# A change to a kernel

A Trainium2 kernel in raw Bass. Each change is traced through the code before it is run; then its result is given, and at the end why.

## The inputs

From the reference program:

~~~python
kernel_name = 'mk_decoder_postln_d1_seqx_r8_cbb2b7'
~~~

The reference program's inputs, by name, type and shape:

~~~text
x: float32 [32, 128, 128]
ctx_1024: float32 [32, 128, 128]
mask_Bx1xSxS2_bk1: bool [32, 1, 128, 128]
L0_attn_w_in: float32 [812, 128]
L0_attn_w_out: float32 [128, 256]
L0_attn_dt_bias: float32 [4]
L0_attn_D: float32 [4]
L0_xattn_Wq: float32 [128, 128]
L0_xattn_bq: float32 [128]
L0_xattn_Wk: float32 [128, 128]
L0_xattn_bk: float32 [128]
L0_xattn_Wv: float32 [128, 128]
L0_xattn_bv: float32 [128]
L0_xattn_Wo: float32 [128, 128]
L0_xattn_bo: float32 [128]
L0_ffn_gate_w: float32 [16, 128]
L0_ffn_gate_bias: float32 [16]
L0_ffn_Wg: float32 [16, 64, 128]
L0_ffn_Wu: float32 [16, 64, 128]
L0_ffn_Wd: float32 [16, 128, 64]
L0_ffn_Ws_g: float32 [128, 128]
L0_ffn_Ws_u: float32 [128, 128]
L0_ffn_Ws_d: float32 [128, 128]
~~~

## The kernel

This version passes the check below. Parts that the changes do not touch are left out, as marked.

~~~python
import math
from contextlib import ExitStack
import concourse.bass as bass
from concourse import mybir
F32 = mybir.dt.float32
F32R = mybir.dt.float32r
BF16 = mybir.dt.bfloat16
U8 = mybir.dt.uint8
ALU = mybir.AluOpType
ACT = mybir.ActivationFunctionType
AX_X = mybir.AxisListType.X
P = 128
NSEQ = 32
GS = 4
NG = NSEQ // GS
GT = GS * P
# ... lines 17 to 19 left out
ROT = 32
PLAIN = P - ROT
# ... lines 22 to 42 left out
        self.sem = ctx.enter_context(nc.semaphore(name))
# ... lines 44 to 46 left out
    def at(self, g, k=0):
        return (g * self.n + (2 * self.n + k + 1)) * self.by
class DmaSem:
    def __init__(self, ctx, nc, name, dmas=1):
        self.sem = [ctx.enter_context(nc.semaphore(f"{name}{k}")) for k in range(2)]
# ... lines 52 to 55 left out
    def at(self, g, par):
        return g * (self.step // 2) + self.step * (4 - par) // 2
def pairs(eng, group):
    with eng.Fori(0, NG // 2 - 1) as i:
        group(2 * i, 0, 2)
        group(2 * i + 1, 1, 2)
    group(NG - 2, 0, 1)
    group(NG - 1, 1, 0)
def ahead(eng, group):
    with eng.Fori(0, NG // 2 - 2) as i:
        group(2 * i, 0, 4)
        group(2 * i + 1, 1, 4)
    for left in range(3, -1, -1):
        group(NG - 1 - left, (NG - 1 - left) % 2, left)
def bc(ap, shape):
    return ap.to_broadcast(shape)
def residual_dve(dve, g, bank, other, normed, done, passed, res, stats, mv, times=1.0):
    residual_sum(dve, g, bank, other, normed, done, res, times)
    statistics(dve, g, done, passed, res, stats, mv)
def residual_sum(dve, g, bank, other, normed, done, res, times=1.0):
    dve.wait_ge(normed.sem, normed.at(g - 1, 3))
    dve.scalar_tensor_tensor(res[:, :, :], other, times, bank[:, :].rearrange("p (b d) -> p b d", b=GS), ALU.mult, ALU.add)\
# ... lines 78 to 86 left out
def normalise_pool(pool, g, res_ready, done, res, mv, rstd, norm_c, out, out_free=None):
    pool.wait_ge(res_ready.sem, res_ready.at(g, 2 * GS))
    pool.tensor_tensor(rstd[:, :], mv[:, :, 1], norm_c[:, 0, :], ALU.add).then_inc(done.sem, 1)
# ... lines 90 to 95 left out
    pool.tensor_tensor(out, res[:, :, :], bc(rstd[:, :, None], [P, GS, P]), ALU.mult).then_inc(done.sem, 1)
# ... lines 97 to 101 left out
def projection_tensors(ctx, nc, t):
    def sb(name, shape, dt=F32):
        return ctx.enter_context(nc.sbuf_tensor(name, shape, dt))
    def sem(name, n=1):
# ... lines 106 to 122 left out
    a.mm = sem("q_mm"), sem("k_mm")
# ... lines 124 to 127 left out
def context_hi(act, a, g, par):
    act.wait_ge(a.d_c.sem[par], a.d_c.at(g, par))
    act.wait_ge(a.mm[1].sem, a.mm[1].at(g - 1))
    act.activation(a.c_hl[:, 0, :], a.cin[:, par, :], ACT.Copy).then_inc(a.a_c.sem, 1)
def x1T_hi(act, a, g, bank):
    act.wait_ge(a.p_x.sem, a.p_x.at(g))
    act.wait_ge(a.mm[0].sem, a.mm[0].at(g - 1))
    act.activation(a.xT_hl[:, 0, :], bank[:, :], ACT.Copy).then_inc(a.a_x.sem, 1)
# ... lines 136 to 138 left out
def x1T_lo(dve, a, g, bank):
    dve.wait_ge(a.a_x.sem, a.a_x.at(g))
    dve.tensor_tensor(a.xT_hl[:, 1, :], bank[:, :], a.xT_hl[:, 0, :].bitcast(F32), ALU.subtract).then_inc(a.v_x.sem, 1)
def part_first(act, a, g, par, which, bank):
    act.wait_ge(a.mm[which].sem, a.mm[which].at(g))
    act.wait_ge(a.stored[which].sem[1 - par], a.stored[which].at(g - 1, 1 - par))
    act.activation(a.part[which][:, 0, :], bank[:, :], ACT.Identity, bias=a.bqk[:, which:which + 1]).then_inc(a.act[which].sem, 1)
def part_second(act, a, g, which):
    act.wait_ge(a.dve[which].sem, a.dve[which].at(g))
    act.activation(a.part[which][:, AT[which][1], :], a.rest[:, which, :], ACT.Copy).then_inc(a.act[which].sem, 1)
def part_rest(dve, a, g, which, bank):
    dve.wait_ge(a.third[which].sem, a.third[which].at(g - 1))
    dve.wait_ge(a.act[which].sem, a.act[which].at(g, 0))
    dve.scalar_tensor_tensor(a.rest[:, which, :], bank[:, :], a.bqk[:, which:which + 1], a.part[which][:, 0, :],
                             ALU.add, ALU.subtract).then_inc(a.dve[which].sem, 1)
# ... lines 154 to 157 left out
def transpose_x1(pe, a, t, src, bank):
    for b in range(GS):
        mm = pe.transpose(bank[:, b * P:(b + 1) * P], src[:, b, :], t["ident32"][:, :])
    mm.then_inc(a.p_x.sem, 1)
def project(pe, a, g, which, bank):
    src, ready = ((a.xT_hl, a.v_x), (a.c_hl, a.v_c))[which]
    pe.wait_ge(ready.sem, ready.at(g))
    for n, (w, v) in enumerate(((0, 0), (0, 1), (1, 0))):
        mm = pe.matmul(bank[:, :], a.wqk_hl[:, which, w, :], src[:, v, :], start=(n == 0), stop=(n == 2))
    mm.then_inc(a.mm[which].sem, 1)
def project_v(pe, t, a, par, bank):
    for b in range(GS):
        mm = pe.matmul(bank[:, b * P:(b + 1) * P], a.cin[:, par, b * P:(b + 1) * P], t["w_v"][:, :], start=True, stop=True)
# ... lines 171 to 177 left out
    for half in range(2):
# ... lines 179 to 189 left out
def mixer_output(pe, t, g, bank):
    pe.wait_ge(t["y_gated"].sem, t["y_gated"].at(g, 1))
    pe.wait_ge(t["x1_res"].sem, t["x1_res"].at(g - 1, 0))
    for b in range(GS):
        for k in range(2):
            mm = pe.matmul(bank[:, b * P:(b + 1) * P], t["y"][:, k, b * P:(b + 1) * P], t["w_out"][:, k, :],
                           start=(k == 0), stop=(k == 1))
    mm.then_inc(t["out_mm"].sem, 1)
def mixer(nc, t, d, psum, a):
    with ExitStack() as ctx:
        def sb(name, shape, dt=F32):
            return ctx.enter_context(nc.sbuf_tensor(name, shape, dt))
        def sem(name, n=1, by=1):
# ... lines 203 to 211 left out
        phase, sine_table = sb("phase", [P, 1]), sb("sine_table", [P, 1])
# ... lines 213 to 234 left out
        s_feat = sem("feat_mm", 6)
        s_hiz = sem("feat_act", 4)
# ... lines 237 to 239 left out
        s_sums, s_summed = (ctx.enter_context(nc.semaphore(n)) for n in ("sums_mm", "sums_copied"))
# ... lines 241 to 246 left out
        s_exp = sem("expo_ready", GS * HEADS)
        s_xg, s_w = sem("xg_ready", 4), sem("w_ready", 2)
        s_prev = [sem(f"prev_loaded{q}", 1, 32) for q in range(2)]
        sp_passed = ctx.enter_context(nc.semaphore("mixer_sp_passed"))
        s_later = ctx.enter_context(nc.semaphore("later_shares"))
        s_mix = sem("mix_ready", GS)
        s_y = sem("y_mm", GS)
        s_yg, s_o, s_x = t["y_gated"], t["out_mm"], t["x_in"]
        c_rot = sb("c_rot", [P, 2, 2, GT])
        act_passed = ctx.enter_context(nc.semaphore("mixer_act_passed"))
        dve_passed = ctx.enter_context(nc.semaphore("mixer_dve_passed"))
        P0, P1, PX0, PX1, GA, GB, PY0, PY1 = psum
        pair = t["pair"]
        HALVES = (slice(0, NSEQ // 2), slice(NSEQ // 2, NSEQ))
        def angles(act, g):
            for k in range(2):
# ... lines 263 to 272 stand in the diff
                act.activation(trig[:, k, :], frac[:, k, :], ACT.Sin, scale=TWO_PI).then_inc(s_trig.sem, 1)
        def split_hi(act, g, par):
            act.wait_ge(s_y.sem, s_y.at(g - 2, 3))
            act.sem_inc(act_passed, 1)
            act.activation(xhl[:, par, 0], xT[:, bass.ds(g * GS, GS), :], ACT.Copy).then_inc(s_hi.sem, 1)
        def steps_of(pool, g):
            pool.wait_ge(s_theta.sem, s_theta.at(g - 1, 1))
            for cs in range(2):
                pool.tensor_tensor(turns[:, :, :, cs, :],
                                   bc(th[:, bass.ds(g * GS, GS), None, :], [P, GS, HEADS, ROT]),
                                   bc(half_dt[:, bass.ds(g * GS, GS), :, None], [P, GS, HEADS, ROT]),
                                   ALU.mult).then_inc(s_turns.sem, 1)
        def fractions(dve, g):
            dve.wait_ge(s_ang.sem, s_ang.at(g, 1))
            dve.wait_ge(s_prod.sem, s_prod.at(g - 1, 3))
            dve.tensor_scalar(whole[:, :, :], ang[:, :, :], ROUND, -ROUND, ALU.add, ALU.add).then_inc(s_whole.sem, 2)
            dve.wait_ge(s_whole.sem, s_whole.at(g, 1))
            dve.wait_ge(s_trig.sem, s_trig.at(g - 1, 1))
            dve.tensor_tensor(frac[:, :, :], ang[:, :, :], whole[:, :, :], ALU.subtract).then_inc(s_frac.sem, 2)
        def split_lo(dve, g, par):
            dve.wait_ge(s_hi.sem, s_hi.at(g))
            dve.tensor_tensor(xhl[:, par, 1], xT[:, bass.ds(g * GS, GS), :], xhl[:, par, 0].bitcast(F32),
                              ALU.subtract)\
                .then_inc(s_lo.sem, 1)
        def theta(pe, g):
            pe.wait_ge(s_turns.sem, s_turns.at(g, 1))
            for k in range(2):
                pe.wait_ge(s_prod.sem, s_prod.at(g - 1, 6 + k))
                for b in range(GS):
                    mm = pe.matmul((P0, P1)[k][:, b * P:(b + 1) * P],
# ... lines 303 to 314 stand in the diff
                    mm = pe.matmul(bank[0:m, :], w[:, i, :], xhl[:, par, v], start=(n == 0), stop=(n == 2))
                mm.then_inc(s_feat.sem, 1)
        def exponents(pool, half):
            dec = decay[:, HALVES[half], :]
            pool.tensor_tensor(dec, dec, soft[:, HALVES[half], 0:4], ALU.mult).then_inc(s_coef, 1)
        def coefficients(pool, half):
            seqs, dt = HALVES[half], soft[:, HALVES[half], 0:4]
            pool.tensor_tensor(gamma[:, seqs, :], gate[:, seqs, :], dt, ALU.mult).then_inc(s_share, 1)
            pool.wait_ge(s_share, 3 * half + 1)
            pool.tensor_tensor(ngate[:, seqs, :], dt, gamma[:, seqs, :], ALU.subtract).then_inc(s_share, 1)
        def sums(pe, half, bank):
            dec = decay[:, HALVES[half], :].rearrange("p b h -> p (b h)")
            pe.wait_ge(s_coef, half + 1)
            pe.matmul(bank[64 * half:64 * half + 64, 0:P], dec, upto[:, :], start=True, stop=True)
            pe.matmul(bank[:, P:P + 64], upto[:, :], dec, start=True, stop=True).then_inc(s_sums, 1)
        def sums_out(act, half, bank):
            rows_of = slice(64 * half, 64 * half + 64)
            act.wait_ge(s_sums, half + 1)
            act.activation(sum_rows[rows_of, :], bank[rows_of, 0:P], ACT.Copy).then_inc(s_summed, 1)
            act.activation(upto_s[:, HALVES[half], :].rearrange("p b h -> p (b h)"), bank[:, P:P + 64], ACT.Copy, scale=-1.0)\
                .then_inc(s_summed, 1)
        def store_sums(sp, half):
            rows_of = slice(64 * half, 64 * half + 64)
            sp.wait_ge(s_summed, 2 * half + 1)
# ... lines 339 to 355 left out
        def alphas(act, half):
            act.wait_ge(s_coef, half + 1)
            act.activation(alpha[:, HALVES[half], :], decay[:, HALVES[half], :], ACT.Exp).then_inc(s_alpha, 1)
        def betas(pool, half):
            seqs = HALVES[half]
            pool.wait_ge(s_alpha, half + 1)
            pool.wait_ge(s_share, 3 * half + 2)
            pool.tensor_tensor(beta[:, seqs, :], ngate[:, seqs, :], alpha[:, seqs, :], ALU.mult).then_inc(s_share, 1)
        flat = t["x1"][:, :, :].rearrange("p b d -> p (b d)")
        begun = [0]
        def view(*shape):
            at, size = begun[0], math.prod(shape)
            begun[0] += size
            assert begun[0] <= NSEQ * P, begun
            names = "abc"[:len(shape)]
            return flat[:, at:at + size].rearrange(f"p ({' '.join(names)}) -> p {' '.join(names)}", **dict(zip(names, shape)))
        w_in, w_dx32 = view(O_S + SMALL), view(D_INNER)
        dt_bias, d_skip, scratch = view(2 * HEADS), view(HEADS), view(P)
        small = view(NSEQ, SMALL)
# ... lines 375 to 381 stand in the diff
        s_act = ctx.enter_context(nc.semaphore("small_act"))
        s_dve = ctx.enter_context(nc.semaphore("small_dve"))
        s_pool = ctx.enter_context(nc.semaphore("mixer_consts"))
        s_wl = ctx.enter_context(nc.semaphore("mixer_weights"))
        s_win = ctx.enter_context(nc.semaphore("w_in_loaded"))
        def first_sp(sp):
            sp.dma_start(w_in[:, :], d["w_inT"]).then_inc(s_win, 16)
            for g in range(NG):
                sp.dma_start(xT[:, g * GS:(g + 1) * GS, :], d["xT"][:, g * GT:(g + 1) * GT]
                             .rearrange("p (b t) -> p b t", t=P)).then_inc(s_xt[g], 16)
            for dst, src in ((wqk[:, 0, :], d["Wq"]), (wqk[:, 1, :], d["Wk"]), (t["w_v"][:, :], d["Wv"]), (t["w_o"][:, :], d["Wo"]),
                             (a.bqk[:, 0:1], d["bq"].rearrange("(p o) -> p o", o=1)),
                             (a.bqk[:, 1:2], d["bk"].rearrange("(p o) -> p o", o=1)),
                             (t["b_v"][:, :], d["bv"].partition_broadcast(P)), (t["b_o"][:, :], d["bo"].partition_broadcast(P))):
                sp.dma_start(dst, src).then_inc(s_att, 16)
            sp.dma_start(a.cin[:, :, :], d["ctxT"][:, 0:2 * GT].rearrange("p (g t) -> p g t", t=GT)).then_inc(s_att, 16)
# ... lines 398 to 405 left out
        def first_pool(pool):
# ... lines 407 to 424 left out
                               pattern=[[1, P]], channel_multiplier=-1)
            pool.wait_ge(s_dve, DONE[0])
            exponents(pool, 0)
            steps_of(pool, 0)
            coefficients(pool, 0)
            betas(pool, 0)
            pool.wait_ge(s_dve, DONE[1])
            exponents(pool, 1)
        def first_pe(pe):
            for s in (s_theta, s_feat, s_xx, s_g, s_y, s_o):
                s.prime(pe)
            pe.wait_ge(s_win, 16)
            for g in range(NG):
                pe.wait_ge(s_xt[g], 16)
                if g >= 2:
                    pe.wait_ge(s_ev, g - 1)
# ... lines 441 to 452 stand in the diff
                s.prime(act)
            act.wait_ge(s_xt[0], 16)
            split_hi(act, 0, 0)
            for half, seqs in enumerate(HALVES):
                for g in range(half * NG // 2, (half + 1) * NG // 2):
                    act.wait_ge(s_mm, g + 1)
                    act.activation(small[:, g * GS:(g + 1) * GS, :], psum[g % 2][:, 0:GS * SMALL], ACT.Copy).then_inc(s_ev, 1)
                act.wait_ge(s_ev, (half + 1) * NG // 2)
                act.activation(th[:, seqs, :], small[:, seqs, 12:SMALL], ACT.Tanh).then_inc(s_act, 1)
                act.activation(ngate[:, seqs, :], small[:, seqs, 8:12], ACT.Exp, scale=-1.0).then_inc(s_act, 1)
                act.wait_ge(s_dve, BIASED[half])
# ... lines 464 to 474 stand in the diff
                steps[0] += 1
                ins.then_inc(s_dve, 1)
                dve.wait_ge(s_dve, steps[0])
            for s in (s_lo, s_prod, s_xg, s_mix, s_yg, s_whole, s_frac):
                s.prime(dve)
            dve.memset(prev[0:1, :, :], 0.0)
            dve.memset(shares[:, 1], 0.0)
            for h in range(2):
                dve.memset(phase[64 * h:64 * h + 32, :], 0.25)
                dve.memset(phase[64 * h + 32:64 * h + 64, :], 0.0)
            link(dve.memset(dt_bias[:, HEADS:], 0.0))
            split_lo(dve, 0, 0)
            dve.wait_ge(s_win, 16)
            dve.wait_ge(s_wl, 48)
            link(dve.tensor_tensor(w_dx32[:, :].rearrange("p (h e) -> p h e", h=HEADS),
                                   w_in[:, O_X:O_X + D_INNER].rearrange("p (h e) -> p h e", h=HEADS),
                                   bc(d_skip[:, :, None], [P, HEADS, HD]), ALU.mult))
            parts = [(w_feat[:, :, c, :].rearrange("p v (h r) -> p v h r", h=4), bc(w_in[:, None, o:o + ROT], [P, 4, ROT]))
                     for c, o in ((0, O_B), (1, O_C))]
            parts += [(w_feat[:, :, c, 0:PLAIN], w_in[:, o + ROT:o + P]) for c, o in ((2, O_B), (3, O_C))]
            parts += [(w_z[:, :, :], w_in[:, O_Z:O_Z + D_INNER]), (w_x[:, :, :], w_in[:, O_X:O_X + D_INNER]),
                      (w_dx[:, :, :], w_dx32[:, :])]
            for w, src in parts:
                dve.tensor_copy(w[:, 0], src).then_inc(s_dve, 1)
            steps[0] += len(parts)
            dve.wait_ge(s_dve, steps[0])
# ... lines 501 to 506 stand in the diff
                link(dve.tensor_tensor(u, small[:, seqs, 0:8], bc(dt_bias[:, None, :], [P, NSEQ // 2, 8]), ALU.add))
                assert steps[0] == BIASED[half], steps
                dve.wait_ge(s_act, 4 * half + 2)
                link(dve.tensor_scalar(gate[:, seqs, :], ngate[:, seqs, :], 1.0, None, ALU.add))
                link(dve.reciprocal(gate[:, seqs, :], gate[:, seqs, :]))
                dve.wait_ge(s_act, 4 * half + 4)
                link(dve.tensor_scalar(s, e, 2.0, None, ALU.add))
                link(dve.reciprocal(q, s))
                link(dve.tensor_tensor(s, e, q, ALU.mult))
                link(dve.tensor_tensor(p, s, s, ALU.mult))
                link(dve.tensor_scalar(q, p, 1.0 / 13, None, ALU.mult))
                for k in range(5, 0, -1):
                    link(dve.scalar_tensor_tensor(q, q, 1.0 / (2 * k + 1), p, ALU.add, ALU.mult))
                link(dve.scalar_tensor_tensor(q, q, 1.0, s, ALU.add, ALU.mult))
                link(dve.tensor_scalar(p, u, 0.0, None, ALU.max))
                link(dve.scalar_tensor_tensor(u, q, 2.0, p, ALU.mult, ALU.add))
                link(dve.tensor_scalar(half_dt[:, seqs, :], soft[:, seqs, 0:4], 0.5, None, ALU.mult))
                link(dve.tensor_scalar(decay[:, seqs, :], soft[:, seqs, 4:8], -1.0, -A_FLOOR, ALU.mult, ALU.min))
                assert steps[0] == DONE[half], steps
# ... lines 526 to 532 left out
        plain = sb("plain", [PLAIN, 2, 2, 2, GT], F32R)
        tz = sb("tz", [P, 2, 2, GT])
# ... lines 535 to 575 left out
                    sp.wait_ge(a.ones, 1)
                    sp.wait_ge(a.stored[1].sem[0], a.stored[1].at(0, 0))
                    stack(sp, a, 0, 0, 1, a.first[1])
                    store_parts(sp, a, 0, 0, 0)
                    stack(sp, a, 0, 1, 1, a.first[1])
                    sp.wait_ge(a.stored[0].sem[0], a.stored[0].at(0, 0))
                    stack(sp, a, 0, 0, 0, a.first[0])
            load_prev(0, 0)
            pairs(sp, group)
        @block.scalar
        def _(act):
            first_act(act)
            for s in (a.a_c, a.a_x, *a.act):
                s.prime(act)
            def plain_hi(g, par):
                for k in range(2):
# ... lines 592 to 602 stand in the diff
                for b in range(GS):
                    if b < GS - 1:
                        expos(act, g, b + 1)
                    elif left:
                        expos(act, g + 1, 0)
                    if left and b == 0:
                        angles(act, g + 1)
                    if not left and b == 0:
                        x1T_hi(act, a, 0, P0)
                        part_first(act, a, 0, 0, 1, P1)
                    if not left and b == 1:
                        part_second(act, a, 0, 1)
                        context_hi(act, a, 1, 1)
                        part_first(act, a, 0, 0, 0, P0)
                    if not left and b == 2:
                        part_second(act, a, 0, 0)
                        part_first(act, a, 1, 1, 1, P1)
                    if not left and b == 3:
                        x1T_hi(act, a, 1, P0)
                        part_second(act, a, 1, 1)
                    if left and b == 1:
                        sines(act, g + 1)
                    if left and b == 2:
                        plain_hi(g + 1, 1 - par)
                if left:
# ... lines 628 to 635 stand in the diff
        def _(pool):
            first_pool(pool)
            for s in (s_x1, *a.third):
                s.prime(pool)
            def inputs_of(g, q):
                pool.wait_ge(s_xg.sem, s_xg.at(g, 2 * q + 1))
                pool.wait_ge(s_prev[q].sem, s_prev[q].at(g))
                w = w_tok[:, 2 * q:2 * q + 2, :]
                pool.tensor_tensor(w, w, prev[:, :, :], ALU.add).then_inc(s_w.sem, 1)
            def normalise(g):
                normalise_pool(pool, g, s_res, s_x1, res, mv, rstd, norm_c, x1[:, bass.ds(g * GS, GS), :])
            def group(g, par, left):
                if not left:
                    part_third(pool, a, 0, 1)
                if left:
                    causal(pool, g + 1, 0)
                inputs_of(g, 1)
                if left:
                    for b in range(1, GS):
                        causal(pool, g + 1, b)
                    if left == 2:
                        steps_of(pool, g + 2)
                else:
                    part_third(pool, a, 0, 0)
                if left:
                    if left == 1:
                        pool.memset(a.first[1][:, :, :].bitcast(F32), TWO_ONES).then_inc(a.ones, 1)
                    inputs_of(g + 1, 0)
                    if left == 2:
                        pool.wait_ge(s_frac.sem, s_frac.at(g + 2, 1))
                        normalise(g)
                if not left:
# ... lines 668 to 677 stand in the diff
            pairs(pool, group)
        @block.vector
        def _(dve):
# ... lines 681 to 703 stand in the diff
                                  (PX0, PX1)[q][:, :].rearrange("p (b h e) -> p (b h) e", b=2, h=HEADS),
                                  bc(shares[:, s, bass.ds(g * GS + 2 * q, 2), :].rearrange("p b h -> p (b h)")[:, :, None],
                                     [P, 2 * HEADS, HD]), ALU.mult).then_inc(s_xg.sem, 1)
            def later_of(g, q):
                dve.wait_ge(s_xx.sem, s_xx.at(g, q))
                dve.wait_ge(s_prev[1 - q].sem, s_prev[1 - q].at(g - 1 + q))
                scaled(g, q, 1, xnext[:, :, :])
            def own_of(g, q):
                dve.wait_ge(s_y.sem, s_y.at(g - 1, 2 * q + 1))
                scaled(g, q, 0, w_tok[:, 2 * q:2 * q + 2, :])
            def group(g, par, left):
                if left:
                    split_lo(dve, g + 1, 1 - par)
                for b in range(GS):
                    if b == 1:
# ... lines 719 to 724 left out
                    dve.tensor_tensor(mix[:, b % 2, :, :].rearrange("p (k j) t -> p j k t", j=2),
                                      pair[:, :, 0:2 * P].rearrange("p j (k t) -> p j k t", k=2),
                                      expo[:, b % 2, :, :].rearrange("p (k j) t -> p j k t", j=2), ALU.mult).then_inc(s_mix.sem, 1)
                    if left and b == 0:
                        fractions(dve, g + 1)
                    if not left and b == 0:
                        x1T_lo(dve, a, 0, P0)
                        part_rest(dve, a, 0, 1, P1)
                    if not left and b == 1:
                        context_lo(dve, a, 1, 1)
                        part_rest(dve, a, 0, 0, P0)
                    if not left and b == 3:
                        part_rest(dve, a, 1, 1, P1)
                    if left and b == 1:
                        rotate(g + 1, 1 - par)
                    if left and b == 2:
                        plain_lo(g + 1, 1 - par)
                dve.wait_ge(s_y.sem, s_y.at(g, 3))
                dve.wait_ge(s_o.sem, s_o.at(g - 1))
                dve.wait_ge(s_prod.sem, s_prod.at(g, 7))
                for k in range(2):
                    dve.scalar_tensor_tensor(y[:, k, :], tz[:, 1, k, :], 0.5, (PY0, PY1)[k][:, :], ALU.mult, ALU.mult)\
                        .then_inc(s_yg.sem, 1)
                if not left:
                    x1T_lo(dve, a, 1, P0)
                    dve.wait_ge(s_o.sem, s_o.at(g))
                    dve.wait_ge(s_x.sem[par], s_x.at(g, par))
                    residual_sum(dve, g, PY1, xres[par][:, :, :], s_x1, s_res, res)
                if left:
                    gates(g + 1)
                    later_of(g + 1, 0)
                    own_of(g + 1, 0)
                    if left == 1:
                        context_lo(dve, a, 0, 0)
# ... lines 759 to 767 stand in the diff
            pairs(dve, group)
        @block.tensor
        def _(pe):
            first_pe(pe)
            for s in (a.p_x, a.p_v, *a.mm):
                s.prime(pe)
            def tokens(g, par, q):
                bank = (PX0, PX1)[q]
                pe.wait_ge(s_xg.sem, s_xg.at(g - 1, 2 * q + 1))
                if q == 1:
                    pe.wait_ge(s_res.sem, s_res.at(g - 1, 0))
                for b in range(2):
                    for n, (a, v) in enumerate(((0, 0), (0, 1), (1, 0))):
                        mm = pe.matmul(bank[:, b * D_INNER:(b + 1) * D_INNER], xhl[:, par, a, 2 * q + b, :],
                                       w_x[:, v, :], start=(n == 0), stop=(n == 2))
                mm.then_inc(s_xx.sem, 1)
            def scores(g, par, b):
                pe.wait_ge(s_mix.sem, s_mix.at(g, b - 1))
                tok = slice(b * P, (b + 1) * P)
                for n, (a, v) in enumerate(((0, 0), (0, 1), (1, 0))):
                    for bank in (GA, GB):
                        pe.matmul(bank[:, 0:2 * P], plain[:, par, 0, a, tok], bc(plain[:, par, 1, v, None, tok], [PLAIN, 2, P]),
                                  start=(n == 0), stop=False, skip_group_check=True)
                for k in range(2):
                    for j, bank in enumerate((GA, GB)):
                        rows = slice(64 * j, 64 * j + 64)
                        mm = pe.matmul(bank[:, k * P:(k + 1) * P], b_rot[rows, par, k, tok], c_rot[rows, par, k, tok],
# ... lines 795 to 800 left out
            def skip(g, par):
                for k in range(2):
                    pe.wait_ge(s_yg.sem, s_yg.at(g - 1, k))
                    for n, (a, v) in enumerate(((0, 0), (0, 1), (1, 0))):
                        pe.matmul((PY0, PY1)[k][:, :], w_dx[:, a, k * P:(k + 1) * P], xhl[:, par, v],
                                  start=(n == 0), stop=False, skip_group_check=True)
            def back(g, b):
                pe.wait_ge(s_mix.sem, s_mix.at(g, b))
                pe.wait_ge(s_w.sem, s_w.at(g, b // 2))
                for h in range(HEADS):
                    mm = pe.matmul((PY0, PY1)[h // 2][64 * (h % 2):64 * (h % 2) + 64, b * P:(b + 1) * P],
# ... lines 812 to 814 left out
            def group(g, par, left):
# ... lines 816 to 818 left out
                if not left:
                    pe.wait_ge(s_prod.sem, s_prod.at(g, 7))
                    pe.wait_ge(s_x1.sem, s_x1.at(0, 3))
                    transpose_x1(pe, a, t, x1[:, 0:GS, :], P0)
                    project(pe, a, 0, 1, P1)
                for b in range(1, GS):
# ... lines 825 to 828 left out
                    if left and b < 3:
                        features(pe, g + 1, 1 - par, (2 * b - 2, 2 * b - 1))
                    if not left and b == 1:
                        project(pe, a, 0, 0, P0)
                    if not left and b == 2:
                        pe.wait_ge(a.dve[1].sem, a.dve[1].at(0))
                        project(pe, a, 1, 1, P1)
                if not left:
                    pe.wait_ge(a.dve[0].sem, a.dve[0].at(0))
                    transpose_x1(pe, a, t, x1[:, GS:2 * GS, :], P0)
                if left:
                    features(pe, g + 1, 1 - par, (4, 5))
                back(g, GS - 1)
                if left:
                    tokens(g + 1, 1 - par, 0)
                if left:
                    first_scores(g + 1, 1 - par)
                    mixer_output(pe, t, g, PX1)
                else:
                    project_v(pe, t, a, 0, GA)
# ... lines 849 to 855 stand in the diff
def attention(nc, t, d, psum, a, e):
    NROW = NP * XD
    UNITS = 4
    DIAG = P + XD
    with ExitStack() as ctx:
        def sb(name, shape, dt=F32):
            return ctx.enter_context(nc.sbuf_tensor(name, shape, dt))
        def sem(name, n=1, by=1):
            return Sem(ctx, nc, name, n, by)
        def raw(name):
            return ctx.enter_context(nc.semaphore(name))
        w_v, w_o, b_v, b_o, cin = t["w_v"], t["w_o"], t["b_v"], t["b_o"], a.cin
        neg_i = a.neg_i
        zeros = sb("zeros", [P, P])
        ones_s = sb("ones_s", [P, GS * UNITS, 2, 16])
        pick_s = sb("pick_s", [P, GS, P])
# ... lines 872 to 910 left out
        def _(sp):
# ... lines 912 to 942 left out
            sp.wait_ge(x1_out.sem, x1_out.at(NG - 1, 3))
            ahead(sp, group)
            sp.wait_ge(p_v.sem, p_v.at(NG - 1))
# ... lines 946 to 948 left out
            sp.wait_ge(p_t.sem, p_t.at(NG - 2, 4 * GS - 1))
# ... lines 950 to 952 left out
        def _(pool):
# ... lines 954 to 967 left out
            def biased(g):
                pool.wait_ge(v_res.sem, v_res.at(g - 1, 0))
                pool.tensor_tensor(xb[:, :, :], x1[:, bass.ds(g * GS, GS), :], bc(b_o[:, None, :], [P, GS, P]), ALU.add)\
# ... lines 971 to 1012 left out
            normalise_pool(pool, NG - 1, t["x1_res"], x1_out, res, mv, rstd, norm_c, x1[:, NSEQ - GS:, :])
            pool.wait_ge(x1_out.sem, x1_out.at(NG - 1, 3))
# ... lines 1015 to 1020 left out
        def _(act):
            for s in (a_exp, a_mt, a_ctx, *d_m, *d_ms, e.a_x, e.a_l, e.a_c, e.a_f, e.d_stored):
                s.prime(act)
            def exps(g, b, p):
                for n in (2 * p, 2 * p + 1):
                    act.wait_ge(p_t.sem, p_t.at(g, 4 * b + n))
                    act.wait_ge(p_u.sem, p_u.at(g, b - 2))
                    act.activation(prob[:, b % 2, ORDER[n], :, :], (TT0, TT1)[n % 2][:, :], ACT.Exp, scale=XD ** -0.5)\
                        .then_inc(a_exp.sem, 1)
            def store_max(g, par, half):
# ... lines 1031 to 1033 left out
                act.activation(nmT[:, tok], PO[:, :].bitcast(BF16)[0:48, tok], ACT.Copy).then_inc(a_mt.sem, 1)
# ... lines 1035 to 1045 left out
            def context(g):
                act.wait_ge(p_u.sem, p_u.at(g, GS - 1))
                act.wait_ge(p_o.sem, p_o.at(g - 1))
                act.activation(ctxT[:, :, :].rearrange("p b t -> p (b t)"), U0[:, :], ACT.Copy).then_inc(a_ctx.sem, 1)
            def group(g, par, left):
# ... lines 1051 to 1055 left out
                if not left:
                    act.wait_ge(e.steps, PREPARED)
# ... lines 1058 to 1091 left out
            for b in range(GS):
                act.activation(mask[:, 1, b, :, :].rearrange("p k t -> p (k t)"),
                               mask8[:, 1, b * KINDS * P:(b + 1) * KINDS * P], ACT.Copy).then_inc(g_mask.sem, 1)
# ... lines 1095 to 1100 left out
        def _(dve):
# ... lines 1102 to 1104 left out
            def values(g, par, bank=PF):
                dve.wait_ge(p_v.sem, p_v.at(g))
                dve.wait_ge(p_u.sem, p_u.at(g - 2, GS - 1))
                for b in range(GS):
                    dst = v_d[:, par, b, :].rearrange("p (i c) -> p i c", i=UNITS)[:, :, 0:P]\
                        .rearrange("p i (c e) -> p i c e", e=4 * XD)[:, :, :, 0:XD]
                    dve.tensor_tensor(dst, bank[:, b * P:(b + 1) * P].rearrange("p (c i e) -> p i c e", c=4, i=4),
                                      b_v[:, :].rearrange("p (c i e) -> p i c e", c=4, i=4), ALU.add).then_inc(v_v.sem, 1)
# ... lines 1113 to 1126 left out
            def split_maxima(g, half):
# ... lines 1128 to 1132 left out
                dve.scalar_tensor_tensor(part(0), of(nmax), 1.0, of(nmax), ALU.mult, ALU.max).then_inc(v_split.sem, 1)
# ... lines 1134 to 1136 left out
                dve.scalar_tensor_tensor(part(1), of(nrest), 1.0, of(nrest), ALU.mult, ALU.max).then_inc(v_split.sem, 1)
                dve.wait_ge(v_split.sem, v_split.at(g, 4 * half + 2))
                dve.scalar_tensor_tensor(part(2), of(nrest), 1.0, part(1), ALU.mult, ALU.subtract).then_inc(v_split.sem, 1)
# ... lines 1140 to 1142 left out
            def norm(g):
# ... lines 1144 to 1146 left out
                dve.tensor_tensor(flat, flat, U1[:, :], ALU.mult).then_inc(v_norm.sem, 1)
# ... lines 1148 to 1173 left out
            def group(g, par, left):
                if not left:
                    dve.wait_ge(e.steps, PREPARED)
# ... lines 1177 to 1207 left out
            statistics(dve, NG - 1, t["x1_res"], dve_passed, res, stats, mv)
            head(0, 0, 4)
            dve.wait_ge(x1_out.sem, x1_out.at(NG - 1, 3))
            ahead(dve, group)
        @block.tensor
        def _(pe):
# ... lines 1214 to 1232 left out
            def masked(banks, par, b, kind):
                for ver in range(2):
                    for j in range(2):
                        rows, half = slice(64 * j, 64 * j + 64), (j + ver) % 2
                        pe.matmul(banks[j][:, :].rearrange("p (i h k) -> p i h k", i=4, h=2)[:, :, half, :],
                                  mask[rows, par, b, kind + ver, :], bc(neg_i[rows, None, 64 * j:64 * j + 64], [64, 4, 64]),
                                  start=(ver == 0), stop=False, skip_group_check=True)
            def products(banks, left_stack, right_stack, k, par, b, p, done):
                half, tok = b // 2, slice(b % 2 * P, b % 2 * P + P)
                for i in range(4):
                    for j in range(2):
                        row, c0 = unit_rows(2 * j + p)
                        mm = pe.matmul(banks[j][:, i * P:(i + 1) * P], left_stack[par][row:row + k, half, c0 + i, tok],
# ... lines 1246 to 1292 left out
            def max_rows(g, half, freed):
                pe.wait_ge(v_split.sem, v_split.at(g, 4 * half + 3))
                pe.wait_ge(*freed)
# ... lines 1296 to 1309 left out
            def group(g, par, left):
                if not left:
                    pe.wait_ge(e.steps, PREPARED)
# ... lines 1313 to 1354 left out
            def first_scores(b, p):
                banks = ((SS0, SS1), (TT0, TT1))[p]
# ... lines 1357 to 1359 left out
                masked(banks, 0, b, 2)
                products(banks, q_stack, k_stack, NROW, 0, b, p, p_s)
# ... lines 1362 to 1366 left out
            max_rows(0, 0, (t["x1_res"].sem, t["x1_res"].at(NG - 1, 0)))
# ... lines 1368 to 1376 left out
            for g in range(NG):
                group(g, g % 2, NG - 1 - g)
class ExpertState:
    pass
def expert_tensors(ctx, nc, t, psum, a):
    def sb(name, shape, dt=F32):
        return ctx.enter_context(nc.sbuf_tensor(name, shape, dt))
    def sem(name, n=1):
# ... lines 1385 to 1395 left out
    e.before = sb("before", [P, 4, 4])
# ... lines 1397 to 1411 left out
    e.loaded, e.steps, e.dve_passed = (ctx.enter_context(nc.semaphore(n)) for n in
# ... lines 1413 to 1433 left out
def gate_and_up(pe, e, g, par, c, banks, freed=None):
    if c == 0:
        pe.wait_ge(e.v_x.sem, e.v_x.at(g))
    for which, done in ((0, e.p_g), (1, e.p_u)):
        if freed:
            pe.wait_ge(freed[which].sem, freed[which].at(g, c - 3))
        for n, (a, v) in enumerate(((0, 0), (0, 1), (1, 0))):
            mm = pe.matmul(banks[which][:, :], e.w_up[:, which, a, c, :], e.xT_hl[par][:, v, :], start=(n == 0), stop=(n == 2))
        mm.then_inc(done.sem, 1)
def prepare_pool(pool, e):
    before, steps = e.before, e.steps
    pool.memset(before[:, :, :], 1.0).then_inc(steps, 1)
    pool.wait_ge(steps, 1)
    pool.affine_select(out=before[:, :, :], in_=before[:, :, :], compare_op=ALU.is_gt, fill=0.0, base=0,
                       pattern=[[1, 4], [-1, 4]], channel_multiplier=0).then_inc(steps, 1)
# ... lines 1449 to 1456 left out
def split_weights(pool, e):
    w_raw, w_up, steps = e.w_raw, e.w_up, e.steps
    pool.wait_ge(e.loaded, 8 * 16)
    for k in range(2):
        pool.tensor_copy(w_up[:, k, 0], w_raw[:, k]).then_inc(steps, 1)
    pool.wait_ge(steps, 4)
    for k in range(2):
        pool.tensor_tensor(w_up[:, k, 1], w_raw[:, k], w_up[:, k, 0].bitcast(F32), ALU.subtract).then_inc(steps, 1)
def x2T_hi(act, e, g, par):
# ... lines 1466 to 1468 left out
    act.activation(e.xT32[:, :], e.PF[:, :], ACT.Copy).then_inc(e.a_f.sem, 1)
    act.wait_ge(e.p_u.sem, e.p_u.at(g - 2, NC - 1))
    act.wait_ge(e.a_f.sem, e.a_f.at(g))
    act.activation(e.xT_hl[par][:, 0, :], e.xT32[:, :], ACT.Copy).then_inc(e.a_x.sem, 1)
def logit_tanh(act, e, g):
    act.wait_ge(e.p_l.sem, e.p_l.at(g))
    act.wait_ge(e.v_sc.sem, e.v_sc.at(g - 1, 0))
    act.activation(e.th16[:, :, :], e.PF[:, 0:GS * EXPERTS], ACT.Tanh, scale=0.5).then_inc(e.a_l.sem, 1)
def copy_weights(act, e, g, par):
    act.wait_ge(e.p_c.sem, e.p_c.at(g))
    act.wait_ge(e.d_stored.sem, e.d_stored.at(g - 1))
    act.activation(e.cw_rows[:, :], e.PF[0:EXPERTS, :], ACT.Copy).then_inc(e.a_c.sem, 1)
# ... lines 1481 to 1485 left out
def expert_scores(dve, e, g):
    dve.wait_ge(e.a_l.sem, e.a_l.at(g))
    dve.wait_ge(e.v_sel.sem, e.v_sel.at(g - 1, 10))
    dve.tensor_scalar(e.score[:, :, :], e.th16[:, :, :], 0.5, 0.5, ALU.mult, ALU.add).then_inc(e.v_sc.sem, 1)
    dve.wait_ge(e.v_sc.sem, e.v_sc.at(g, 0))
    dve.wait_ge(e.v_grp.sem, e.v_grp.at(g - 1, 1))
    dve.tensor_tensor(e.biased[:, :, :], e.score[:, :, :], bc(e.bias[:, None, :], [P, GS, EXPERTS]), ALU.add)\
        .then_inc(e.v_sc.sem, 1)
def group_sums(dve, e, g):
# ... lines 1495 to 1500 left out
    step(1, dve.tensor_tensor(e.sum2[:, :, :], four[:, :, :, 0], four[:, :, :, 1], ALU.add))
    gs = e.gsum[:, :, :].rearrange("p b q -> p (b q)")
    dve.tensor_tensor(e.cross[:, :], e.hi2[:, :, 0], e.hi2[:, :, 1], ALU.add).then_inc(e.v_grp.sem, 1)
    step(3, dve.tensor_tensor(gs, e.sum2[:, :, 0], e.sum2[:, :, 1], ALU.max))
    step(4, dve.tensor_tensor(gs, gs, e.cross[:, :], ALU.max))
def rank_groups(dve, e, g):
# ... lines 1507 to 1512 left out
    step(6, dve.scalar_tensor_tensor(e.tie[:, :, :, :], e.lead[:, :, :, :], 0.0, bc(e.before[:, None, :, :], [P, GS, 4, 4]),
                                     ALU.is_ge, ALU.mult))
    step(7, dve.scalar_tensor_tensor(e.tie[:, :, :, :], e.lead[:, :, :, :], 0.0, e.tie[:, :, :, :], ALU.is_gt, ALU.max))
    step(8, dve.tensor_reduce(e.rank[:, :, :], e.tie[:, :, :, :], AX_X, ALU.add))
    dve.wait_ge(e.v_sel.sem, e.v_sel.at(g - 1, 0))
    step(9, dve.tensor_scalar(e.penalty[:, :, :], e.rank[:, :, :], 2.0, -1.0e30, ALU.is_ge, ALU.mult))
def select_experts(dve, e, g):
# ... lines 1520 to 1523 left out
    step(0, dve.tensor_tensor(e.open_[:, :, 0:EXPERTS].rearrange("p b (q e) -> p b q e", q=4),
                              e.biased[:, :, :].rearrange("p b (q e) -> p b q e", q=4),
                              bc(e.penalty[:, :, :, None], [P, GS, 4, 4]), ALU.add))
# ... lines 1527 to 1535 left out
def share_weights(dve, e, g):
# ... lines 1537 to 1539 left out
    step(10, dve.scalar_tensor_tensor(e.chosen[:, :, :], e.marked[:, :, 0:EXPERTS], TAKEN, e.score[:, :, :], ALU.is_ge, ALU.mult))
    step(11, dve.tensor_reduce(e.wsum[:, :], e.chosen[:, :, :], AX_X, ALU.add))
    step(12, dve.tensor_scalar(e.wsum[:, :], e.wsum[:, :], 1e-20, None, ALU.add))
    step(13, dve.reciprocal(e.wsum[:, :], e.wsum[:, :]))
    dve.wait_ge(e.p_c.sem, e.p_c.at(g - 1))
    dve.scalar_tensor_tensor(e.cw[:, :, :], e.chosen[:, :, :], SCALE, bc(e.wsum[:, :, None], [P, GS, EXPERTS]),
                             ALU.mult, ALU.mult).then_inc(e.v_sel.sem, 1)
def transpose_x2(pe, e, src):
    for b in range(GS):
        mm = pe.transpose(e.PF[:, b * P:(b + 1) * P], src[:, b, :], e.ident32[:, :])
# ... lines 1550 to 1553 left out
        mm = pe.matmul(e.PF[:, b * EXPERTS:(b + 1) * EXPERTS], e.xT32[:, b * P:(b + 1) * P], e.wg_raw[:, :], start=True, stop=True)
# ... lines 1555 to 1559 left out
        mm = pe.transpose(e.PF[0:EXPERTS, b * P:(b + 1) * P], e.cw[:, b, :], e.ident32[:, :])
    mm.then_inc(e.p_c.sem, 1)
def experts(nc, t, d, out, psum, e):
    with ExitStack() as ctx:
        def sb(name, shape, dt=F32):
            return ctx.enter_context(nc.sbuf_tensor(name, shape, dt))
        def sem(name, n=1, by=1):
            return Sem(ctx, nc, name, n, by)
        def raw(name):
            return ctx.enter_context(nc.semaphore(name))
# ... lines 1570 to 1585 left out
        def _(sp):
# ... lines 1587 to 1603 left out
            sp.wait_ge(x2_out.sem, x2_out.at(NG - 1, 3))
            pairs(sp, group)
            for g in (NG - 2, NG - 1):
                sp.wait_ge(d_out.sem[g % 2], d_out.at(g, g % 2))
        @block.gpsimd
        def _(pool):
# ... lines 1610 to 1615 left out
            normalise_pool(pool, NG - 1, t["x2_res"], x2_out, res, mv, rstd, norm_c, x2[:, NSEQ - GS:, :])
# ... lines 1617 to 1644 left out
        def _(dve):
            for s in (v_gu, v_hid, v_res):
                s.prime(dve)
            def hidden(g, par, c):
# ... lines 1649 to 1655 left out
                dve.tensor_tensor(dst, sg[:, k, :], UU[k][:, :], ALU.mult).then_inc(v_gu.sem, 1)
                if c:
                    dve.wait_ge(v_gu.sem, v_gu.at(g, c))
                    dve.wait_ge(d_share[(c - 1) // 2].sem, d_share[(c - 1) // 2].at(g))
                    dve.tensor_tensor(hid[:, c, :], gu[:, k, :], e.share[(c - 1) // 4][:, (c - 1) % 4, :], ALU.mult).then_inc(v_hid.sem, 1)
            def group(g, par, left):
# ... lines 1662 to 1677 left out
                if g == 0:
                    dve.wait_ge(x2_out.sem, x2_out.at(NG - 1, 3))
# ... lines 1680 to 1682 left out
            for g in range(NG):
                group(g, g % 2, min(2, NG - 1 - g))
# ... lines 1685 to 1717 left out
def build(nc, d, out):
    with ExitStack() as ctx:
        t = {}
        low = [ctx.enter_context(nc.psum_tensor(f"bank{k}", [P, 512], F32)) for k in range(4)]
        t["pair"] = ctx.enter_context(nc.psum_tensor("bank_pair", [P, 2, 512], F32))
        psum = [*low, *(t["pair"][:, j, :] for j in range(2)),
                *(ctx.enter_context(nc.psum_tensor(f"bank{k}", [P, 512], F32)) for k in range(6, 8))]
# ... lines 1725 to 1778 left out
~~~

## The check

Each version is built for the chip and then run in the instruction-level simulator with its race detector on. The run must end, and the outputs must be finite and agree with the reference within bounds. A version can fail by a data race, a semaphore race, a deadlock, NaN or inf, wrong values, a read of memory that it has not written, or a refusal by the build. The simulator fills memory that was never written with NaN and refuses most reads of bytes that still belong to an earlier tile. The race detector takes semaphore waits and drains, with what follows from them, as order. Queue order serves between TensorE's matmuls and transposes, except in the row-tile case below; on another engine it does not order a compute instruction's write after an earlier compute instruction's read, whatever the distance. It also counts as data races, when nothing orders them, two engines on one PSUM bank and 32-partition quadrant, reads included; two matmuls from different row tiles of one tiling mode into one bank and quadrant; and two Pool instructions in which different Q7 cores both read or both write the same 16 partitions, the cores being counted from each operand's start partition. A wait on an engine's compute instruction covers its earlier compute instructions. Most reads of SBUF or PSUM bytes last written under another tensor's name are refused, padding included.

## Change 1, to the kernel above

~~~diff
--- before.py
+++ after.py
@@ -263,10 +263,10 @@
                 act.wait_ge(s_theta.sem, s_theta.at(g, k))
                 act.wait_ge(s_frac.sem, s_frac.at(g - 1, k))
                 act.activation(ang[:, k, :], (P0, P1)[k][:, :], ACT.Identity, bias=phase[:, 0:1]).then_inc(s_ang.sem, 1)
-        def sines(act, g, half=None):
+        def sines(act, g):
             act.activation(sine_table[:, :], phase[:, 0:1], ACT.Sin)
-            if half:
-                sums_out(act, half, PX1)
+            sines_of(act, g)
+        def sines_of(act, g):
             for k in range(2):
                 act.wait_ge(s_frac.sem, s_frac.at(g, k))
                 act.wait_ge(s_prod.sem, s_prod.at(g - 1, 3))
@@ -303,12 +303,14 @@
                                    turns[:, b, 2 * k:2 * k + 2, :, :].rearrange("p h c r -> p (h c r)"),
                                    upto[:, :], start=True, stop=True)
                 mm.then_inc(s_theta.sem, 1)
-        def features(pe, g, par, cs):
+        FIRST = (P0, P1, GA, GB, PY0, PY1)
+        def features(pe, g, par, cs, own=None):
             pe.wait_ge(s_lo.sem, s_lo.at(g))
             freed = [(s_ang, 0), (s_ang, 1), (s_prod, 1), (s_prod, 3), (s_prod, 4), (s_prod, 5)]
             for c in cs:
-                bank = (P0, P1)[c % 2]
-                pe.wait_ge(freed[c][0].sem, freed[c][0].at(g, freed[c][1]))
+                bank = own[c] if own else (P0, P1)[c % 2]
+                if c < 2 or not own:
+                    pe.wait_ge(freed[c][0].sem, freed[c][0].at(g, freed[c][1]))
                 m = (P, P, PLAIN, PLAIN, P, P)[c]
                 w = w_feat[:, :, c, 0:m] if c < 4 else w_z[:, :, (c - 4) * P:(c - 3) * P]
                 for n, (i, v) in enumerate(((0, 0), (0, 1), (1, 0))):
@@ -375,7 +377,7 @@
         e8, s8, q8, p8 = (view(NSEQ, 2 * HEADS) for _ in range(4))
         wqk = view(2, P)
         s_att = ctx.enter_context(nc.semaphore("att_weights"))
-        BIASED, DONE = (17, 36), (34, 53)
+        WEIGHTS, BIASED, DONE = 16, (17, 36), (34, 53)
         s_xt = [ctx.enter_context(nc.semaphore(f"xt_loaded{g}")) for g in range(NG)]
         s_mm = ctx.enter_context(nc.semaphore("small_mm"))
         s_ev = ctx.enter_context(nc.semaphore("small_copied"))
@@ -441,12 +443,15 @@
                 for b in range(GS):
                     mm = pe.matmul(psum[g % 2][:, b * SMALL:(b + 1) * SMALL], xT[:, g * GS + b, :],
                                    w_in[:, O_S:], start=True, stop=True)
-                mm.then_inc(s_mm, 1)
+                    mm.then_inc(s_mm, 1)
+                if g == NG // 2 - 1:
+                    pe.wait_ge(s_dve, WEIGHTS)
+                    features(pe, 0, 0, (2,), FIRST)
             pe.wait_ge(s_ev, NG)
             pe.wait_ge(s_pool, 2)
             sums(pe, 0, PX0)
             theta(pe, 0)
-            features(pe, 0, 0, (0, 1))
+            features(pe, 0, 0, (3, 0, 1), FIRST)
             sums(pe, 1, PX1)
         def first_act(act):
             for s in (s_hi, s_hiz, s_exp, s_ang, s_trig):
@@ -464,11 +469,6 @@
                 act.activation(e8[:, seqs, :], soft[:, seqs, :], ACT.Abs).then_inc(s_act, 1)
                 act.wait_ge(s_act, 4 * half + 3)
                 act.activation(e8[:, seqs, :], e8[:, seqs, :], ACT.Exp, scale=-1.0).then_inc(s_act, 1)
-            sums_out(act, 0, PX0)
-            alphas(act, 0)
-            angles(act, 0)
-            alphas(act, 1)
-            sines(act, 0, 1)
         def first_dve(dve):
             steps = [0]
             def link(ins):
@@ -501,6 +501,7 @@
             for w, src in parts:
                 dve.tensor_tensor(w[:, 1], src, w[:, 0].bitcast(F32), ALU.subtract).then_inc(s_dve, 1)
             steps[0] += len(parts)
+            assert steps[0] == WEIGHTS, steps
             for half, seqs in enumerate(HALVES):
                 u, e, s, q, p = (x[:, seqs, :] for x in (soft, e8, s8, q8, p8))
                 dve.wait_ge(s_ev, (half + 1) * NG // 2)
@@ -592,11 +593,14 @@
                     act.wait_ge(s_feat.sem, s_feat.at(g, 2 + k))
                     act.wait_ge(s_g.sem, s_g.at(g - 2, 2 * GS - 1))
                     act.activation(plain[:, par, k, 0, :], (P0, P1)[k][0:PLAIN, :], ACT.Copy).then_inc(s_hiz.sem, 1)
-            def gates(g):
+            def first_plain_hi(k):
+                act.wait_ge(s_feat.sem, s_feat.at(0, k))
+                act.activation(plain[:, 0, k, 0, :], FIRST[2 + k][0:PLAIN, :], ACT.Copy).then_inc(s_hiz.sem, 1)
+            def gates(g, banks=(P0, P1)):
                 for k in range(2):
                     act.wait_ge(s_feat.sem, s_feat.at(g, 4 + k))
                     act.wait_ge(s_yg.sem, s_yg.at(g - 1, k))
-                    act.activation(tz[:, 0, k, :], (P0, P1)[k][:, :], ACT.Tanh, scale=0.5).then_inc(s_hiz.sem, 1)
+                    act.activation(tz[:, 0, k, :], banks[k][:, :], ACT.Tanh, scale=0.5).then_inc(s_hiz.sem, 1)
             def group(g, par, left):
                 if left:
                     split_hi(act, g + 1, 1 - par)
@@ -628,8 +632,16 @@
                     gates(g + 1)
                 if left == 1:
                     context_hi(act, a, 0, 0)
-            plain_hi(0, 0)
-            gates(0)
+            first_plain_hi(0)
+            sums_out(act, 0, PX0)
+            alphas(act, 0)
+            angles(act, 0)
+            act.activation(sine_table[:, :], phase[:, 0:1], ACT.Sin)
+            first_plain_hi(1)
+            sines_of(act, 0)
+            sums_out(act, 1, PX1)
+            alphas(act, 1)
+            gates(0, FIRST[4:6])
             expos(act, 0, 0)
             pairs(act, group)
         @block.gpsimd
@@ -668,10 +680,10 @@
                     normalise(g - 1)
                     part_third(pool, a, 1, 1)
             coefficients(pool, 1)
-            betas(pool, 1)
             for b in range(2):
                 causal(pool, 0, b)
             steps_of(pool, 1)
+            betas(pool, 1)
             for b in range(2, GS):
                 causal(pool, 0, b)
             inputs_of(0, 0)
@@ -681,23 +693,23 @@
             first_dve(dve)
             for s in (s_res, a.v_c, a.v_x, *a.dve):
                 s.prime(dve)
-            def rotate(g, par):
+            def rotate(g, par, at=0):
                 dve.wait_ge(s_g.sem, s_g.at(g - 2, 2 * GS - 1))
-                dve.wait_ge(s_feat.sem, s_feat.at(g, 0))
+                dve.wait_ge(s_feat.sem, s_feat.at(g, at))
                 dve.wait_ge(s_trig.sem, s_trig.at(g, 1))
                 dve.tensor_tensor(b_rot[:, par, :, :], bc(P0[:, None, :], [P, 2, GT]), trig[:, :, :], ALU.mult).then_inc(s_prod.sem, 2)
-                dve.wait_ge(s_feat.sem, s_feat.at(g, 1))
+                dve.wait_ge(s_feat.sem, s_feat.at(g, at + 1))
                 dve.tensor_tensor(c_rot[:, par, :, :], bc(P1[:, None, :], [P, 2, GT]), trig[:, :, :], ALU.mult).then_inc(s_prod.sem, 2)
-            def plain_lo(g, par):
+            def plain_lo(g, par, banks=(P0, P1)):
                 for k in range(2):
                     dve.wait_ge(s_hiz.sem, s_hiz.at(g, k))
-                    dve.tensor_tensor(plain[:, par, k, 1, :], (P0, P1)[k][0:PLAIN, :], plain[:, par, k, 0, :].bitcast(F32),
+                    dve.tensor_tensor(plain[:, par, k, 1, :], banks[k][0:PLAIN, :], plain[:, par, k, 0, :].bitcast(F32),
                                       ALU.subtract).then_inc(s_prod.sem, 1)
-            def gates(g):
+            def gates(g, banks=(P0, P1)):
                 for k in range(2):
                     dve.wait_ge(s_hiz.sem, s_hiz.at(g, 2 + k))
                     dve.wait_ge(s_yg.sem, s_yg.at(g - 1, k))
-                    dve.scalar_tensor_tensor(tz[:, 1, k, :], tz[:, 0, k, :], 1.0, (P0, P1)[k][:, :], ALU.add, ALU.mult)\
+                    dve.scalar_tensor_tensor(tz[:, 1, k, :], tz[:, 0, k, :], 1.0, banks[k][:, :], ALU.add, ALU.mult)\
                         .then_inc(s_prod.sem, 1)
             def scaled(g, q, s, dst):
                 dve.tensor_tensor(dst.rearrange("p b (h e) -> p (b h) e", h=HEADS),
@@ -759,9 +771,9 @@
                     dve.wait_ge(s_o.sem, s_o.at(g))
                     dve.wait_ge(s_x.sem[par], s_x.at(g, par))
                     residual_dve(dve, g, PX1, xres[par][:, :, :], s_x1, s_res, dve_passed, res, stats, mv)
-            rotate(0, 0)
-            plain_lo(0, 0)
-            gates(0)
+            plain_lo(0, 0, FIRST[2:4])
+            rotate(0, 0, 2)
+            gates(0, FIRST[4:6])
             dve.wait_ge(s_later, 16)
             later_of(0, 0)
             own_of(0, 0)
@@ -849,7 +861,8 @@
                     mixer_output(pe, t, g, PY1)
                     pe.wait_ge(a.dve[1].sem, a.dve[1].at(1))
                     project(pe, a, 1, 0, P1)
-            features(pe, 0, 0, range(2, 6))
+            features(pe, 0, 0, (4, 5), FIRST)
+            pe.wait_ge(s_summed, 2)
             tokens(0, 0, 0)
             first_scores(0, 0)
             pairs(pe, group)
~~~

### Trace

1. Hunks in order.
- `sines` loses its `half` argument, and `sines_of` holds the trig loop.
- `features` gains `own`; FIRST = (P0, P1, GA, GB, PY0, PY1). With `own`, the `freed` waits stay only for c < 2.
- WEIGHTS = 16 is added.
- In `first_pe`, `mm.then_inc(s_mm, 1)` is indented one level deeper. After g = 3, PE waits on `s_dve` and runs feature 2 into GA. Later the order is (3, 0, 1).
- `first_act` loses its tail: both `sums_out`, both `alphas`, `angles` and `sines`.
- `first_dve` gains an assert.
- ACT gets `first_plain_hi`, `gates` takes `banks`, and the tail reappears in the scalar block.
- Pool moves `betas(pool, 1)` after `steps_of(pool, 1)`.
- DVE's `rotate` takes `at`; `plain_lo` and `gates` take banks; `plain_lo` now precedes `rotate`.
- PE's last features become (4, 5), with a wait for `s_summed` at 2 before `tokens`.

2. Count of WEIGHTS. Links: the `dt_bias` memset is 1 and `w_dx32` is 2. `parts` has 2 + 2 + 3 = 7 entries, so the high copies bring it to 9 and the low ones to 16. The new assert holds, and BIASED[0] = 17 is one link later, as before.

3. Can the PE wait for 16 deadlock? DVE reaches 16 after `s_win`, `s_wl` and `split_lo(dve, 0, 0)`, which needs ACT's `split_hi(act, 0, 0)`. That is issued after `s_xt[0]` and `split_hi`'s wait for `s_y`, which PE's prime meets. None of these needs PE past g = 3, and the wait sits after the g = 3 matmuls, so DVE's later `s_ev` wait for 4 is served too. No cycle here.

4. Feature numbering. Issue order is 2, 3, 0, 1, 4, 5, so `s_feat` slot 0 is c = 2, slot 1 is c = 3, slots 2 and 3 are c = 0 and 1, and slots 4 and 5 are the gates. `first_plain_hi(k)` waits at (0, k) and reads FIRST[2 + k]: GA for k = 0, GB for k = 1. `rotate(0, 0, 2)` waits for slots 2 and 3 and reads P0 and P1. `gates(0, FIRST[4:6])` waits for 4 + k and reads PY0 and PY1. All agree.

5. Order of `s_prod` in group 0. `plain_lo` now gives increments 1 and 2, and `rotate` gives 2 + 2, so the total after both is 6 either way. Waits within group 0 on the intermediate values could differ. The waits in `features` at slots 1, 3, 4 and 5 are skipped for group 0, since c >= 2 and `own` applies. The waits inside `first_scores` are left out.

6. The `s_mm` hunk. Before, the increment came once per g, after the last of four matmuls. Now the lines are `for b in range(GS): mm = pe.matmul(psum[g % 2][:, b * SMALL:(b + 1) * SMALL], ...)` followed by `mm.then_inc(s_mm, 1)` inside the b loop. Each g adds 4: after g = 0 the value is 4, after g = 1 it is 8, after g = 7 it is 32. Does the consumer follow? In `first_act` the unchanged line is `act.wait_ge(s_mm, g + 1)`, and no hunk touches it.

7. First trip by hand, g = 0. ACT waits for `s_mm` >= 1, which is met when the matmul for b = 0 completes. It then issues `act.activation(small[:, 0:GS, :], psum[0][:, 0:GS * SMALL], ACT.Copy)`, which reads the columns of b = 0, 1, 2 and 3 of P0. The matmuls for b = 1, 2 and 3 carry increments 2, 3 and 4, which ACT has not waited for. Nothing else links them: `s_xt[0]` concerns the DMA, and `split_hi` reads only `xT`. So PE writes columns SMALL to 4 * SMALL of P0 unordered with ACT's read of the same bytes.

8. Second trip, g = 1: ACT waits for 2, met by b = 1 of g = 0. The read of P1 is then ordered after no matmul of g = 1. Middle trip, g = 4: the wait is for 5, met by b = 0 of g = 1. PE's own guard `pe.wait_ge(s_ev, g - 1)` allows g = 4 to write P0 after `s_ev` reaches 3, which orders the rewrite after the g = 2 read, but nothing orders the read of g = 4 after its writes. Last trip, g = 7: the wait is for 8, met by b = 3 of g = 1.

9. Could another rule still order it? The Trainium skill's PSUM page says that a TensorE write and a ScalarE read on one bank and quadrant at the same time collide, even at different columns, and must be guarded by a semaphore. Queue order on PE says nothing about ACT. In g = 0 the value 1 covers only the first matmul. This is therefore a data race on P0, both by bytes and by bank. A read before the write could also return unwritten or old bytes, but that depends on timing.

10. Is it a semaphore race as well? `s_mm` is incremented by PE alone, in program order, since the Trainium skill's TensorE page states that matmuls start and complete in order. Value 1 always comes from g = 0, b = 0. The wait is deterministic, only too early, so C does not describe it.

11. Remaining places. `sums(pe, 0, PX0)` is read by `sums_out(act, 0, PX0)`, two `s_summed` increments, and `pe.wait_ge(s_summed, 2)` precedes `tokens(0, 0, 0)`, which overwrites PX0. That closes. PX1 is read by `sums_out(act, 1, PX1)` before ACT's `gates` and `expos`; where `tokens` for q = 1 is called is left out.

12. Theta and the small banks. `pe.wait_ge(s_ev, NG)` comes before `theta`, so P0 and P1 are evacuated by then. Features 0 and 1 keep their `s_ang` waits, which cover ACT's `angles` reads. ACT reaches `angles` after `first_plain_hi(0)` and `sums_out(act, 0, PX0)`, both of which PE issues before blocking on `s_ang`. No deadlock.

13. PY0 and PY1 hold the gate features. `skip(0, ...)` waits only for `s_yg` at (-1, k), which is primed, so its order after DVE's `gates` must come from elsewhere. The call of `skip` and the waits in `first_scores` are left out; no verdict rests on this.

14. `betas(pool, 1)` after `steps_of(pool, 1)`: it waits for `s_alpha` at 2, which ACT issues after `sines_of(act, 0)` and `sums_out(act, 1, PX1)`. These need theta 0 and DVE work, not Pool's later instructions among the printed lines, so the move does not create a visible cycle.

15. Weighing. The misplaced increment makes every early copy of the small projections race with PE's matmuls, on every schedule as far as ordering goes, beginning with the first group. NaN or wrong values would follow only if the timing makes the read really early. The expected first report is a data race between the ACT copy and the PE matmuls on P0 or P1.

Verdict before the run: it fails with a data race (chance of passing: 3 in 100).

### Result

The version read memory that it had not written, or went out of bounds.

~~~text
RuntimeError: Attempt to read data for psum tensor bank1 (id: 2) accessed memory that's uninitialized
~~~

## Trying a fix

Steps 6 and 8 found it. `bank1` is P1, that is `psum[1]`, first read by ACT's copy at g = 1. Its wait for `s_mm` >= 2 is met by b = 1 of g = 0, before P1 is written. The message gives an id, 2, but no column.

~~~diff
--- before.py
+++ after.py
@@ -444,5 +444,5 @@
                     mm = pe.matmul(psum[g % 2][:, b * SMALL:(b + 1) * SMALL], xT[:, g * GS + b, :],
                                    w_in[:, O_S:], start=True, stop=True)
-                    mm.then_inc(s_mm, 1)
+                mm.then_inc(s_mm, 1)
                 if g == NG // 2 - 1:
                     pe.wait_ge(s_dve, WEIGHTS)
~~~

One increment per g, on the fourth matmul, again makes `g + 1` mean that all columns of that bank are written, and the total is 8. The early feature 2 follows that increment, so ACT can still supply `s_ev` at 4. The remaining risk is a fault hidden so far: the reuse of PX1, PY0 and PY1 after group 0's first reads rests partly on left-out waits. That risk looks small. Chance of passing: 90 in 100.

The patched version passed the check.

The run confirms that one increment per `g` removes the failing read and that no second fault shows in the simulator; the patched version was not run on a chip. The patch cures the fault and keeps the early features, `FIRST` and the moved calls. It gives up only the increments of b = 0, 1 and 2, which no correct copy of the whole group could use. The forecast's doubt about PX1, PY0 and PY1 rested on left-out waits, and the pass shows no fault there.

## Why change 1 failed

The deciding rule is the check's: a wait on an engine's compute instruction covers that instruction and the engine's earlier compute instructions, not its later ones. Before the change the only increment of each `g` sat on the matmul of b = 3, so `act.wait_ge(s_mm, g + 1)` covered every column that the copy reads.

The kernel would be wrong on a chip too. ACT could copy data left in the bank, and the Trainium skill's PSUM page says that a TensorE write and a ScalarE read at once on one bank and quadrant collide, and that such a read mostly gets wrong data.

The trace in hindsight. The cause was found in steps 6 to 8, and their counts stand. The forecast went wrong in step 15. Step 9 had said that a read "could also return unwritten or old bytes, but that depends on timing", and took its example from g = 0. Step 15 then expected a race report on `P0` or `P1`, assuming without a check that this comes before a read of unwritten memory.

Step 8 already held the stronger fact: "The read of P1 is then ordered after no matmul of g = 1". Had it gone on, the printed code shows no earlier writer of `P1`. It also shows that PE at g = 1 first waits for its own `xT` load, while ACT at g = 1 needs from `s_mm` only an increment of g = 0. A read of an empty bank is then the likely first event. For g = 0 the matmuls likely finish while ACT is still in `split_hi(act, 0, 0)`, which would explain why the first bank is not named; this was not run. The patched version passed with the `skip` and `gates` lines of step 13 unchanged.

To carry over. When an increment moves into or out of a loop, recount the semaphore against every unchanged wait, and check whether the early reader can meet a bank whose first writer has not yet run: that gives a read of unwritten memory, besides the race.
